# A change to a kernel

A Trainium2 kernel in raw Bass. Each change is traced through the code before it is run; then its result is given, and at the end why.

## The inputs

From the reference program:

~~~python
kernel_name = 'mk_macaron_d1_jaxref_r8_1f7a91'
~~~

The reference program's inputs, by name, type and shape:

~~~text
L0_attn_x: float32 [1, 2048, 128]
L0_attn_in_proj_w: float32 [128, 288]
L0_attn_conv_w: float32 [4, 1, 288]
L0_attn_conv_b: float32 [288]
L0_attn_theta: float32 [1, 1, 32, 4, 4]
L0_attn_decay_slopes: float32 [28]
L0_attn_anchor_slopes: float32 [4]
L0_attn_score_scale: float32 [32]
L0_attn_deriv_logits: float32 [3]
L0_attn_norm_scale: float32 [32]
L0_attn_W_re: float32 [16, 4]
L0_attn_W_im: float32 [16, 4]
L0_attn_out_proj_w: float32 [128, 128]
L0_ffn_gate_w: float32 [8, 128]
L0_ffn_gate_b: float32 [8]
L0_ffn_w1: float32 [8, 512, 128]
L0_ffn_b1: float32 [8, 512]
L0_ffn_w2: float32 [8, 128, 512]
L0_ffn_b2: float32 [8, 128]
~~~

## The kernel

This version passes the check below. Parts that the changes do not touch are left out, as marked.

~~~python
from contextlib import ExitStack
import numpy as np
import concourse.bass as bass
from concourse import mybir
F32 = mybir.dt.float32
BF16 = mybir.dt.bfloat16
I32 = mybir.dt.int32
ALU = mybir.AluOpType
ACT = mybir.ActivationFunctionType
AX = mybir.AxisListType
P = 128
L = 2048
D = 128
NT = L // P
GT = 4
NG = NT // GT
CH = GT * P
E = 8
HID = 512
HC = HID // P
NBLK = NT + E - 1
RING = 4
LEAD = 3
TURNS = (NBLK - LEAD - RING) // RING
K = 32
H = D // K
M = 4
A = 4
CK = 4
PAD = CK - 1
TOTAL = 2 * D + K
EPS = 1e-5
# ... lines 33 to 37 left out
class Steps:
    def __init__(self, engine, semaphore):
        self.engine, self.semaphore, self.count = engine, semaphore, 0
    def did(self, instruction):
        self.count += 1
        instruction.then_inc(self.semaphore, 1)
    def wait(self):
        self.engine.wait_ge(self.semaphore, self.count)
# ... lines 46 to 53 stand in the diff
        def pb(name, shape=(P, 512), dt=F32):
            return ctx.enter_context(nc.psum_tensor(name, list(shape), dt))
        def sem(name):
            return ctx.enter_context(nc.semaphore(name))
# ... lines 58 to 62 left out
        w2_sb = sb("w2_sb", [P, E, HC, D])
        b1_sb = sb("b1_sb", [P, E, HID])
        b2_sb = sb("b2_sb", [P, E, D])
# ... lines 66 to 77 stand in the diff
        wri_sb = sb("wri_sb", [P, 2, M, H])
        wbd_sb = sb("wbd_sb", [P, 2 * M, K, H])
        ow_sb = sb("ow_sb", [P, D])
        ident = sb("ident", [P, P])
        head_mask = sb("head_mask", [P, K])
        before = sb("before", [P, P], BF16)
        ones_b = sb("ones_b", [P, P], BF16)
        first_tile = sb("first_tile", [P, E, NT])
        rev_e = sb("rev_e", [P, E])
        ones_e = sb("ones_e", [P, E])
# ... lines 88 to 102 stand in the diff
        re8 = sb("re8", [P, 4, E])
        mx = sb("mx", [P, NT])
        slot_i = sb("slot_i", [P, NT], I32)
        cmp_b = sb("cmp_b", [1, NBLK, E])
        exp_f = sb("exp_f", [1, NBLK])
        exp_i = sb("exp_i", [1, NBLK], I32)
        xT = sb("xT", [P, PAD + L])
# ... lines 110 to 119 stand in the diff
        cs = sb("cs", [P, M, CH])
        ga, g_sb = hb[:, 0, :], hb[:, 1, :]
        dmx, ygt = hT[:, 0, :], hT[:, 1, :]
        num = sb("num", [P, 2 * M + 1, CH])
        carry = sb("carry", [P, 2 * M + 1, 1])
# ... lines 125 to 131 stand in the diff
        p_b = pb("p_b")
        p_c = pb("p_c")
        p_d = pb("p_d")
        p_y = pb("p_y")
        p_x = pb("p_x")
        p_h, p_ht = (p_a, p_b), (p_c, p_d)
        p_xs, p_ys = (p_x, p_t), (p_y, p_m)
        LOG = p_m[:, 0:P].rearrange("p (n e) -> p n e", e=E)
        RANK = p_m[:, P:2 * P].rearrange("p (e n) -> p e n", e=E)
        TOT = p_m[:, 2 * P:3 * P].rearrange("p (e n) -> p e n", e=E)
        SQS = p_m[:, 3 * P:4 * P]
        s_x = [sem(f"s_x{g}") for g in range(NG)]
# ... lines 144 to 148 left out
        s_rows = [sem(f"s_rows{i}") for i in range(RING)]
# ... lines 150 to 153 left out
        const_ready = sem("const_ready")
        wz_ready = sem("wz_ready")
        wbd_ready = sem("wbd_ready")
        th_ready = sem("th_ready")
        pre_dve = sem("pre_dve")
        pre_act = sem("pre_act")
        xn_ready = sem("xn_ready")
        xt_done = sem("xt_done")
        xT_ready = sem("xT_ready")
# ... lines 163 to 171 left out
        th_done = sem("th_done")
        hT_ready = sem("hT_ready")
# ... lines 174 to 179 stand in the diff
        pw_ready = sem("pw_ready")
        zv_done = sem("zv_done")
        zg_done = sem("zg_done")
        pwp_done = sem("pwp_done")
        pwp_used = sem("pwp_used")
        val_ready = sem("val_ready")
        gate_ready = sem("gate_ready")
        uv_ready = sem("uv_ready")
# ... lines 188 to 196 left out
        dmx_ready = sem("dmx_ready")
# ... lines 198 to 202 left out
        yt_ready = sem("yt_ready")
        o_done = sem("o_done")
# ... lines 205 to 211 stand in the diff
            x_v = x.rearrange("(n p) d -> p n d", p=P)
            out_v = out.rearrange("(n p) d -> p n d", p=P)
            for g in range(NG):
# ... lines 215 to 226 stand in the diff
                sp.dma_start(dst, src).then_inc(s_small, 16)
            sp.wait_ge(const_ready, 1)
            sp.dma_start(sorted_v, zeros[:, :].rearrange("p (a d) -> p a d", a=1).broadcast_to([P, NBLK, D])).then_inc(s_zero, 16)
            sp.dma_start(w1_sb[:, :, :], w1).then_inc(s_w1, 16)
            sp.dma_start(b1_sb[:, :, :].rearrange("p e h -> p (e h)"), b1.broadcast_to([P, E * HID])).then_inc(s_b, 16)
            sp.dma_start(w2_sb[:, :, :, :], w2).then_inc(s_w2, 16)
            sp.dma_start(b2_sb[:, :, :].rearrange("p e d -> p (e d)"), b2.broadcast_to([P, E * D])).then_inc(s_b, 16)
            def blocks(f):
                b0 = NBLK * f
                def load(b, r):
                    sp.dma_start(rows[:, r % RING, :], sorted_v[:, bass.ds(b, 1), :].rearrange("p a d -> p (a d)")).then_inc(s_rows[r % RING], 16)
                def store(b):
                    sp.wait_ge(yb_ready, b + b0 + 1)
                    sp.dma_start(slot_v[:, bass.ds(b, 1), :], res[:, bass.ds(b, 1), :]).then_inc(s_store, 16)
                def turn(b, r):
                    sp.wait_ge(tx_done, b + b0 - RING + 1)
                    load(b, r)
                    if r > RING:
                        store(b - RING - 1)
                sp.wait_ge(s_scat, 16 * NT * (f + 1))
                for b in range(RING):
                    load(b, b)
                for b in range(RING, RING + LEAD):
                    turn(b, b)
                with sp.Fori(0, TURNS) as t:
                    for r in range(RING + LEAD, 2 * RING + LEAD):
                        turn(t * RING + r, r)
                for b in range(NBLK - RING - 1, NBLK):
                    store(b)
            blocks(0)
            blocks(1)
            for g in range(NG):
                sp.wait_ge(x_ready, 2 * NG + g + 1)
                sp.dma_start(out_v[:, GT * g:GT * (g + 1), :], xr[:, GT * g:GT * (g + 1), :]).then_inc(s_out, 16)
            sp.wait_ge(s_out, 16 * NG)
        @block.gpsimd
        def _(pool):
            steps = Steps(pool, pool_step)
            g_ = nc.gpsimd
            g_.memset(zeros[:, :], 0.0).then_inc(const_ready, 1)
# ... lines 267 to 271 left out
            steps.did(g_.memset(first_tile[:, :, :], 1.0))
            steps.did(g_.memset(ones_e[:, :], 1.0))
            steps.did(g_.memset(carry[:, :, :], 0.0))
# ... lines 275 to 282 stand in the diff
            steps.did(g_.affine_select(out=before[:, :], in_=before[:, :], compare_op=ALU.is_ge, fill=0.0, base=-1,
                                       pattern=[[1, P]], channel_multiplier=-1))
            steps.did(g_.memset(first_tile[:, :, 0:1], 0.0))
            steps.then(g_.affine_select(out=head_mask[:, :], in_=head_mask[:, :], compare_op=ALU.is_ge, fill=0.0, base=0,
                                        pattern=[[-H, K]], channel_multiplier=1))
# ... lines 288 to 296 stand in the diff
                                        ns_sb[:, :, :].rearrange("p r (m a) -> p r m a", a=1).broadcast_to([P, 2, M, H]), ALU.mult))
            for i in range(2 * M):
                g_.tensor_tensor(wbd_sb[:, i, :, :],
                                 wri_sb[:, i // M, i % M, :].rearrange("p (a h) -> p a h", a=1).broadcast_to([P, K, H]),
                                 head_mask[:, :].rearrange("p (k a) -> p k a", a=1).broadcast_to([P, K, H]),
                                 ALU.mult).then_inc(wbd_ready, 1)
            def scatter(f):
# ... lines 304 to 306 left out
                for n in range(NT):
                    g_.indirect_dma_start(out=sorted_rows[:, :], out_offset=bass.IndirectOffsetOnAxis(ap=slot_i[:, n:n + 1], axis=0),
                                          in_=xn[:, n, :], in_offset=None).then_inc(s_scat, 16)
            def gather(f):
                pool.wait_ge(s_store, 16 * NBLK * (f + 1))
                if f:
                    pool.wait_ge(x_ready, NG)
# ... lines 314 to 325 left out
            def imag(c):
# ... lines 327 to 331 left out
                g_.tensor_tensor(num[:, M:2 * M, :], sn[:, :, :],
                                 g_sb.rearrange("p (a n) -> p a n", a=1).broadcast_to([P, M, CH]), ALU.mult).then_inc(im_ready, 1)
# ... lines 334 to 343 left out
        def _(act):
            steps = Steps(act, act_step)
            def to_free(q):
                g = q % NG
                act.wait_ge(xt_done, q + 1)
                nc.scalar.copy(xT[:, PAD + CH * g:PAD + CH * (g + 1)], p_t[:, :]).then_inc(xT_ready, 1)
# ... lines 350 to 360 stand in the diff
                    act.wait_ge(tx_done, b + b0 + 1)
                    if r + b0 >= 2:
                        act.wait_ge(h_done, b + b0 - 1)
                    nc.scalar.copy(xsT[:, r % 2, :], p_xs[r % 2][:, 0:P]).then_inc(xsT_ready, 1)
                def relu(b, r):
                    act.wait_ge(th_done, b + b0 + 1)
                    if r + b0 >= 2:
                        act.wait_ge(y_done, b + b0 - 1)
                    nc.scalar.activation(hT[:, r % 2, :], p_ht[r % 2][:, :], ACT.Relu).then_inc(hT_ready, 1)
                copy_x(0, 0)
                copy_x(1, 1)
                for b in range(LEAD):
                    copy_x(b + 2, b + 2)
                    relu(b, b)
                with act.Fori(0, TURNS) as t:
                    for r in range(LEAD, LEAD + RING):
                        copy_x(t * RING + (r + 2), r + 2)
                        relu(t * RING + r, r)
                for b in range(NBLK - RING, NBLK):
# ... lines 380 to 397 stand in the diff
                if c >= 1:
                    act.wait_ge(im_ready, c)
                nc.scalar.activation(sn[:, :, :], vb[:, :, :], ACT.Sin, scale=-TWO_PI).then_inc(sin_ready, 1)
# ... lines 401 to 403 left out
                nc.scalar.activation(cs[:, :, :], ub[:, :, :], ACT.Sin, scale=-TWO_PI, bias=half_pi[:, :]).then_inc(cos_ready, 1)
            def squares(c):
# ... lines 406 to 408 left out
                nc.scalar.activation(sq[:, 0:M, :], num[:, 0:M, :], ACT.Square).then_inc(sq_ready, 1)
                act.wait_ge(dmx_ready, c + 1)
# ... lines 411 to 425 stand in the diff
            mm = nc.tensor.matmul
            pe.wait_ge(const_ready, 2)
            def turn(q):
                pe.wait_ge(xn_ready, GT * (q + 1))
                if q >= 1:
                    pe.wait_ge(xT_ready, q)
                for n in range(GT):
                    last = nc.tensor.transpose(p_t[:, P * n:P * (n + 1)], xn[:, GT * (q % NG) + n, :], ident[:, :])
                last.then_inc(xt_done, 1)
            def logits(q):
                g = q % NG
                pe.wait_ge(xT_ready, q + 1)
                if q >= 2 * NG:
                    pe.wait_ge(slot_ready, 1)
                for n in range(GT * g, GT * (g + 1)):
                    last = mm(LOG[:, n, :], xT[:, PAD + P * n:PAD + P * (n + 1)], gw_sb[:, :], start=True, stop=True)
                last.then_inc(lg_done, 1)
            def ranks(f):
# ... lines 444 to 446 left out
                mm(p_m[:, 2 * P:3 * P], ones_b[:, :], oh_v, start=True, stop=True).then_inc(rank_done, 1)
            def blocks(f):
                b0 = NBLK * f
                def turn_x(b, r):
                    loads = f * ((NBLK - r % RING + RING - 1) // RING) + r // RING + 1
                    pe.wait_ge(s_rows[r % RING], 16 * loads + (b - r) * (16 // RING))
# ... lines 453 to 460 stand in the diff
                    mm(p_h[r % 2][:, :], xsT[:, r % 2, :], w1_sb[:, bass.ds(e, 1), :].rearrange("p a h -> p (a h)"),
                       start=True, stop=True).then_inc(h_done, 1)
                def turn_h(b, r):
                    pe.wait_ge(hb_ready, b + b0 + 1)
                    if r + b0 >= 2:
                        pe.wait_ge(hT_ready, b + b0 - 1)
# ... lines 467 to 474 stand in the diff
                    for j in range(HC):
                        last = mm(p_ys[r % 2][:, 0:P], hT[:, r % 2, P * j:P * (j + 1)],
                                  w2_sb[:, bass.ds(e, 1), j, :].rearrange("p a d -> p (a d)"),
                                  start=(j == 0), stop=(j == HC - 1))
                    last.then_inc(y_done, 1)
                pe.wait_ge(ids_ready, f + 1)
# ... lines 481 to 540 stand in the diff
                    if i == M:
                        pe.wait_ge(im_sums, M * (c + 1))
                    last = mm(p_y[:, :], wbd_sb[:, i, :, :].rearrange("p k h -> p (k h)"), num[:, i, :],
                              start=(i == 0), stop=(i == 2 * M - 1))
                last.then_inc(w_done, 1)
            def square_sums(c):
# ... lines 547 to 549 left out
                for n in range(GT):
                    for i in range(2 * M + 1):
                        last = mm(SQS[:, K * n:K * (n + 1)], sq[:, i, P * n:P * (n + 1)], head_mask[:, :],
                                  start=(i == 0), stop=(i == 2 * M))
                last.then_inc(sq_done, 1)
            def spread_rs(c):
                pe.wait_ge(rs_ready, c + 1)
                if c >= 1:
                    pe.wait_ge(yt_ready, c)
                for n in range(GT):
                    last = spread(p_d[:, P * n:P * (n + 1)], rs[:, n, :, :])
                last.then_inc(rsp_done, 1)
            def outputs(c):
                pe.wait_ge(yt_ready, c + 1)
                if c >= 1:
                    pe.wait_ge(x_ready, NG + c)
                for n in range(GT):
                    last = mm(p_x[:, P * n:P * (n + 1)], ygt[:, P * n:P * (n + 1)], ow_sb[:, :], start=True, stop=True)
                last.then_inc(o_done, 1)
            pe.wait_ge(s_small, N_SMALL)
            for q in range(NG):
                turn(q)
# ... lines 572 to 593 stand in the diff
        def _(dve):
            steps = Steps(dve, dve_step)
            v = nc.vector
            ts, tt, stt = v.tensor_scalar, v.tensor_tensor, v.scalar_tensor_tensor
            def over(ap, n):
                return ap.rearrange("p (a m) -> p a m", a=1).broadcast_to([ap.shape[0], n, ap.shape[1]])
            def each(ap, n):
                return ap.rearrange("p (m a) -> p m a", a=1).broadcast_to([ap.shape[0], ap.shape[1], n])
            def rsqrt(y, a, t):
                steps.then(ts(y.bitcast(I32), a.bitcast(I32), -0.5, RSQRT_SEED, ALU.mult, ALU.add))
                for _ in range(3):
                    steps.then(stt(t, y, -0.5, y, ALU.mult, ALU.mult))
                    steps.then(tt(t, t, a, ALU.mult))
                    steps.then(stt(y, t, 1.5, y, ALU.add, ALU.mult))
            def half_sum(g, f):
# ... lines 609 to 636 stand in the diff
                steps.then(tt(by_token, LOG, over(gb_sb[:, :], NT), ALU.add))
                steps.then(v.tensor_reduce(mx[:, :], by_token, AX.X, ALU.max))
                steps.then(tt(rt[:, 0, :, :], lg[:, :, :], over(mx[:, :], E), ALU.is_equal))
                steps.then(tt(rt[:, 0, :, :], rt[:, 0, :, :], each(rev_e[:, :], NT), ALU.mult))
                steps.then(v.tensor_reduce(mx[:, :], rt[:, 0, :, :].rearrange("p e n -> p n e"), AX.X, ALU.max))
                tt(oh[:, :, :], rt[:, 0, :, :], over(mx[:, :], E), ALU.is_equal).then_inc(oh_ready, 1)
# ... lines 643 to 660 left out
            def blocks(f):
                b0 = NBLK * f
                def add_b1(b, r):
                    e = dve.value_load(exp_i[0:1, bass.ds(b, 1)], min_val=0, max_val=E - 1)
                    dve.wait_ge(h_done, b + b0 + 1)
                    if r + b0 >= 2:
                        dve.wait_ge(th_done, b + b0 - 1)
                    tt(hb[:, r % 2, :], p_h[r % 2][:, :], b1_sb[:, bass.ds(e, 1), :].rearrange("p a h -> p (a h)"),
                       ALU.add).then_inc(hb_ready, 1)
                def add_b2(b, r):
                    e = dve.value_load(exp_i[0:1, bass.ds(b, 1)], min_val=0, max_val=E - 1)
                    dve.wait_ge(y_done, b + b0 + 1)
                    tt(res[:, bass.ds(b, 1), :].rearrange("p a d -> p (a d)"), p_ys[r % 2][:, 0:P],
                       b2_sb[:, bass.ds(e, 1), :].rearrange("p a d -> p (a d)"), ALU.add).then_inc(yb_ready, 1)
                if f == 0:
                    dve.wait_ge(s_b, 32)
                else:
                    dve.wait_ge(s_store, 16 * NBLK)
                add_b1(0, 0)
                for b in range(LEAD):
                    add_b1(b + 1, b + 1)
                    if b:
                        add_b2(b - 1, b - 1)
                with dve.Fori(0, TURNS) as t:
                    for r in range(LEAD, LEAD + RING):
                        add_b1(t * RING + (r + 1), r + 1)
                        add_b2(t * RING + (r - 1), r - 1)
                for b in range(NBLK - RING, NBLK):
                    if b + 1 < NBLK:
                        add_b1(b + 1, b + 1)
                    add_b2(b - 1, b - 1)
# ... lines 692 to 728 stand in the diff
            def envelope(c):
                x_c = val[:, c % 2, :]
                dve.wait_ge(val_ready, c + 1)
                steps.then(ts(ga, x_c, dmix[:, 6:7], dmix[:, 4:5], ALU.mult, ALU.add))
                steps.then(tt(ga, ga, x_c, ALU.mult))
                dve.wait_ge(pwp_done, c + 1)
# ... lines 735 to 737 left out
                stt(g_sb, ga, dmix[:, 3:4], p_c[:, :], ALU.add, ALU.mult).then_inc(g_ready, 1)
                v.tensor_tensor_scan(num[:, 2 * M, :], p_c[:, :], ga, carry[:, 2 * M, :], ALU.add, ALU.bypass).then_inc(pwp_used, 1)
# ... lines 740 to 742 left out
                ts(dmx, num[:, 2 * M, :], 1e-4, None, ALU.max).then_inc(dmx_ready, 1)
            def running_sums(c):
# ... lines 745 to 749 left out
                tt(num[:, 0:M, :], cs[:, :, :], over(g_sb, M), ALU.mult).then_inc(re_ready, 1)
                dve.wait_ge(re_ready, c + 1)
                for m in range(M):
                    v.tensor_tensor_scan(num[:, m, :], num[:, m, :], num[:, m, :], carry[:, m, :], ALU.add, ALU.bypass).then_inc(re_sums, 1)
                dve.wait_ge(im_ready, c + 1)
                for m in range(M, 2 * M):
                    v.tensor_tensor_scan(num[:, m, :], num[:, m, :], num[:, m, :], carry[:, m, :], ALU.add, ALU.bypass).then_inc(im_sums, 1)
# ... lines 757 to 759 left out
            def scale(c):
# ... lines 761 to 765 left out
                v.tensor_copy(rs[:, :, :, :].rearrange("p n k h -> p (n k) h"), each(nw[:, 1, :], H)).then_inc(rs_ready, 1)
            def gated(c):
                dve.wait_ge(rsp_done, c + 1)
# ... lines 769 to 791 stand in the diff
            for c in range(NG):
                running_sums(c)
# ... lines 794 to 804 stand in the diff
                half_sum(g, 1)
def kernel(**inputs):
    import concourse.bacc as _bacc
# ... lines 808 to 814 stand in the diff
        "gate_b": a["ffn_gate_b"].reshape(1, E),
        "w1": a["ffn_w1"].transpose(2, 0, 1),
        "b1": a["ffn_b1"].reshape(1, E * HID),
# ... lines 818 to 828 stand in the diff
        "out_w": a["attn_out_proj_w"],
# ... lines 830 to 838 left out
~~~

## The check

Each version is built for the chip and then run in the instruction-level simulator with its race detector on. The run must end, and the outputs must be finite and agree with the reference within bounds. A version can fail by a data race, a semaphore race, a deadlock, NaN or inf, wrong values, a read of memory that it has not written, or a refusal by the build. The simulator fills memory that was never written with NaN and refuses most reads of bytes that still belong to an earlier tile.

## Change 1, to the kernel above

~~~diff
--- before.py
+++ after.py
@@ -46,8 +46,8 @@
     def then(self, instruction):
         self.did(instruction)
         self.wait()
-def build(nc, x, gate_w, gate_b, w1, b1, w2, b2, in_w, conv_w, conv_b, theta, slopes, score_scale,
-          deriv, norm_scale, w_reim, out_w, out):
+def build(nc, x, gate_w, gate_b, w1, b1, w2, b2, in_w, conv_w, conv_b, theta, score_par, deriv,
+          norm_scale, w_reim, out_w, out):
     with ExitStack() as ctx:
         def sb(name, shape, dt=F32):
             return ctx.enter_context(nc.sbuf_tensor(name, shape, dt))
@@ -66,12 +66,10 @@
         gw_sb = sb("gw_sb", [P, E])
         gb_sb = sb("gb_sb", [P, E])
         inw_sb = sb("inw_sb", [P, TOTAL])
-        cw_sb = sb("cw_sb", [P, CK, TOTAL])
-        cbs_sb = sb("cbs_sb", [P, K])
+        cw_sb = sb("cw_sb", [P, CK, 2 * D])
         cbv_sb = sb("cbv_sb", [P, 2])
         th_sb = sb("th_sb", [P, M])
-        sl_sb = sb("sl_sb", [P, K])
-        ss_sb = sb("ss_sb", [P, K])
+        sp_sb = sb("sp_sb", [P, CK + 3])
         dl_sb = sb("dl_sb", [P, 3])
         dmix = sb("dmix", [P, 8])
         ns_sb = sb("ns_sb", [P, 2, M])
@@ -88,15 +86,18 @@
         blk_no = sb("blk_no", [1, NBLK])
         zeros = sb("zeros", [P, D])
         half_pi = sb("half_pi", [P, 1])
-        dist = sb("dist", [P, NT, K])
-        tw = sb("tw", [P, NT, K])
+        expand = sb("expand", [P, P])
+        pos = sb("pos", [P, CH])
+        tw = sb("tw", [P, CH])
+        anchor = sb("anchor", [P, 4])
+        head_i = sb("head_i", [P, 1], I32)
         xr = sb("xr", [P, NT, D])
         xn = sb("xn", [P, NT, D])
         yg = sb("yg", [P, NT, D])
         rows = sb("rows", [P, RING, D])
         res = sb("res", [P, NBLK, D])
-        st = sb("st", [P, GT, 6])
-        ln = sb("ln", [P, 8, GT])
+        st = sb("st", [P, NT, 6])
+        ln = sb("ln", [P, 8, NT])
         lg = sb("lg", [P, E, NT])
         oh = sb("oh", [P, E, NT], BF16)
         rt = sb("rt", [P, 2, E, NT])
@@ -110,10 +111,11 @@
         xsT = sb("xsT", [P, 2, P])
         hb = sb("hb", [P, 2, HID])
         hT = sb("hT", [P, 2, HID])
-        sx = sb("sx", [P, NT, K])
-        pw = yg[:, :, :].rearrange("p n (k h) -> p n k h", h=H)
+        zs = sb("zs", [P, PAD + CH])
+        sx = sb("sx", [P, CH])
+        pw = sb("pw", [P, CH])
         val = sb("val", [P, 2, CH])
-        gate = sb("gate", [P, 2, CH])
+        gate = sb("gate", [P, 3, CH])
         ub = sb("ub", [P, M, CH])
         vb = sb("vb", [P, M, CH])
         sn = res[:, 0:NT, :].rearrange("p n d -> p (n d)").rearrange("p (m t) -> p m t", m=M)
@@ -125,7 +127,7 @@
         sq = sb("sq", [P, 2 * M + 1, CH])
         nw = sb("nw", [P, 4, P])
         rs = sb("rs", [P, GT, K, H])
-        ln1 = sb("ln1", [P, 5, K])
+        ln1 = sb("ln1", [P, 5])
         p_t = pb("p_t")
         p_m = pb("p_m")
         p_a = pb("p_a")
@@ -174,6 +176,7 @@
         y_done = sem("y_done")
         yb_ready = sem("yb_ready")
         x_ready = sem("x_ready")
+        zs_ready = sem("zs_ready")
         s_done = sem("s_done")
         sx_ready = sem("sx_ready")
         ex_ready = sem("ex_ready")
@@ -205,7 +208,7 @@
         dve_step = sem("dve_step")
         pool_step = sem("pool_step")
         act_step = sem("act_step")
-        N_SMALL = 14 * 16
+        N_SMALL = 12 * 16
         block = ctx.enter_context(nc.Block())
         @block.sync
         def _(sp):
@@ -215,12 +218,10 @@
                 sp.dma_start(xr[:, GT * g:GT * (g + 1), :], x_v[:, GT * g:GT * (g + 1), :]).then_inc(s_x[g], 16)
             for dst, src in ((gw_sb[:, :], gate_w), (gb_sb[:, :], gate_b.broadcast_to([P, E])),
                              (inw_sb[:, :], in_w),
-                             (cw_sb[:, :, :].rearrange("p a b -> p (a b)"), conv_w.broadcast_to([P, CK * TOTAL])),
-                             (cbs_sb[:, :], conv_b[:, 2 * D:TOTAL].broadcast_to([P, K])),
+                             (cw_sb[:, :, :].rearrange("p a b -> p (a b)"), conv_w.broadcast_to([P, CK * 2 * D])),
                              (cbv_sb[:, 0:1], conv_b[:, 0:D].rearrange("a p -> p a")),
                              (cbv_sb[:, 1:2], conv_b[:, D:2 * D].rearrange("a p -> p a")),
-                             (th_sb[:, :], theta), (sl_sb[:, :], slopes.broadcast_to([P, K])),
-                             (ss_sb[:, :], score_scale.broadcast_to([P, K])),
+                             (th_sb[:, :], theta), (sp_sb[:, :], score_par),
                              (dl_sb[:, :], deriv.broadcast_to([P, 3])),
                              (ns_sb[:, :, :], norm_scale), (wri_sb[:, :, :, :], w_reim),
                              (ow_sb[:, :], out_w)):
@@ -275,8 +276,8 @@
             steps.did(g_.memset(xT[:, 0:PAD], 0.0))
             steps.did(g_.iota(rev_e[:, :], pattern=[[-1, E]], base=E, channel_multiplier=0, allow_small_or_imprecise_dtypes=True))
             steps.did(g_.iota(blk_no[:, :], pattern=[[1, NBLK]], base=0, channel_multiplier=0, allow_small_or_imprecise_dtypes=True))
-            steps.did(g_.iota(dist[:, :, 0:K - A], pattern=[[-P, NT], [0, K - A]], base=L - 1, channel_multiplier=-1, allow_small_or_imprecise_dtypes=True))
-            steps.did(g_.iota(dist[:, :, K - A:K], pattern=[[P, NT], [0, A]], base=0, channel_multiplier=1, allow_small_or_imprecise_dtypes=True))
+            steps.did(g_.iota(head_i[:, :], pattern=[[0, 1]], base=0, channel_multiplier=1))
+            steps.did(g_.memset(expand[:, :], 1.0))
             steps.wait()
             steps.did(g_.affine_select(out=ident[:, :], in_=ident[:, :], compare_op=ALU.not_equal, fill=1.0, base=0,
                                        pattern=[[-1, P]], channel_multiplier=1))
@@ -288,9 +289,14 @@
             g_.affine_select(out=head_mask[:, :], in_=head_mask[:, :], compare_op=ALU.is_ge, fill=0.0, base=H - 1,
                              pattern=[[H, K]], channel_multiplier=-1).then_inc(const_ready, 1)
             pool.wait_ge(const_ready, 2)
+            for c in range(NG):
+                e = expand[K * c:K * (c + 1), :]
+                steps.then(g_.iota(pos[K * c:K * (c + 1), :], pattern=[[1, CH]], base=CH * c, channel_multiplier=0, allow_small_or_imprecise_dtypes=True))
+                steps.then(g_.affine_select(out=e, in_=e, compare_op=ALU.is_ge, fill=0.0, base=0, pattern=[[1, P]], channel_multiplier=-H))
+                steps.then(g_.affine_select(out=e, in_=e, compare_op=ALU.is_ge, fill=0.0, base=H - 1, pattern=[[-1, P]], channel_multiplier=H))
             pool.wait_ge(s_small, N_SMALL)
             g_.tensor_tensor(cw_sb[:, :, :], cw_sb[:, :, :],
-                             inw_sb[:, :].rearrange("p (a n) -> p a n", a=1).broadcast_to([P, CK, TOTAL]),
+                             inw_sb[:, 0:2 * D].rearrange("p (a n) -> p a n", a=1).broadcast_to([P, CK, 2 * D]),
                              ALU.mult).then_inc(wz_ready, 1)
             g_.tensor_scalar(th_sb[:, :], th_sb[:, :], float(1 / (2 * np.pi)), 0.0, ALU.mult, ALU.add).then_inc(th_ready, 1)
             steps.then(g_.tensor_tensor(wri_sb[:, :, :, :], wri_sb[:, :, :, :],
@@ -350,11 +356,11 @@
             for g in range(NG):
                 to_free(g)
             act.wait_ge(pre_dve, 1)
-            nc.scalar.activation(ln1[:, 1, :], ln1[:, 0, :], ACT.Exp, scale=-1.0).then_inc(pre_act, 1)
+            nc.scalar.activation(ln1[:, 1:2], ln1[:, 0:1], ACT.Exp, scale=-1.0).then_inc(pre_act, 1)
             act.wait_ge(pre_dve, 2)
             nc.scalar.activation(dl_sb[:, :], dl_sb[:, :], ACT.Exp).then_inc(pre_act, 1)
             act.wait_ge(pre_dve, 3)
-            nc.scalar.activation(tw[:, :, :], dist[:, :, :], ACT.Exp).then_inc(pre_act, 1)
+            nc.scalar.activation(tw[:, :], pos[:, :], ACT.Exp, scale=ln1[:, 0:1]).then_inc(pre_act, 1)
             def blocks(f):
                 b0 = NBLK * f
                 def copy_x(b, r):
@@ -380,18 +386,17 @@
                     if b + 2 < NBLK:
                         copy_x(b + 2, b + 2)
                     relu(b, b)
-            blocks(0)
-            for g in range(NG):
-                to_free(NG + g)
-            act.wait_ge(sx_ready, 1)
-            nc.scalar.activation(sx[:, :, :], sx[:, :, :], ACT.Exp).then_inc(ex_ready, 1)
-            def front(c):
+            def values(c):
+                act.wait_ge(zv_done, c + 1)
+                if c >= 2:
+                    act.wait_ge(uv_ready, 2 * M * (c - 1))
+                    act.wait_ge(dmx_ready, c - 1)
+                nc.scalar.activation(val[:, c % 2, :], p_a[:, :], ACT.Identity, bias=cbv_sb[:, 0:1]).then_inc(val_ready, 1)
+            def gates(c):
                 act.wait_ge(zg_done, c + 1)
-                if c >= 2:
-                    act.wait_ge(yt_ready, c - 1)
-                nc.scalar.activation(gate[:, c % 2, :], p_b[:, :], ACT.Silu, bias=cbv_sb[:, 1:2]).then_inc(gate_ready, 1)
-                act.wait_ge(zv_done, c + 1)
-                nc.scalar.activation(val[:, c % 2, :], p_a[:, :], ACT.Identity, bias=cbv_sb[:, 0:1]).then_inc(val_ready, 1)
+                if c >= 3:
+                    act.wait_ge(yt_ready, c - 2)
+                nc.scalar.activation(gate[:, c % 3, :], p_b[:, :], ACT.Silu, bias=cbv_sb[:, 1:2]).then_inc(gate_ready, 1)
             def trig(c):
                 act.wait_ge(r_ready, c + 1)
                 nc.scalar.activation(ub[:, :, :], vb[:, :, :], ACT.Abs).then_inc(abs_ready, 1)
@@ -411,15 +416,31 @@
                 nc.scalar.activation(sq[:, 2 * M, :], dmx, ACT.Square, scale=float(np.sqrt(EPS / S_DIV / H))).then_inc(sq_ready, 1)
                 act.wait_ge(im_sums, M * (c + 1))
                 nc.scalar.activation(sq[:, M:2 * M, :], num[:, M:2 * M, :], ACT.Square).then_inc(sq_ready, 1)
-            front(0)
+            blocks(0)
+            to_free(NG)
+            to_free(NG + 1)
+            values(0)
+            to_free(NG + 2)
+            values(1)
+            to_free(NG + 3)
+            act.wait_ge(s_done, 1)
+            nc.scalar.copy(zs[:, 0:PAD], p_y[:, 0:PAD]).then_inc(zs_ready, 1)
+            nc.scalar.copy(zs[:, PAD:PAD + CH], p_x[:, :]).then_inc(zs_ready, 1)
+            act.wait_ge(sx_ready, 1)
+            nc.scalar.activation(sx[:, :], sx[:, :], ACT.Exp).then_inc(ex_ready, 1)
+            gates(0)
             trig(0)
+            gates(1)
             for c in range(NG):
-                if c + 1 < NG:
-                    front(c + 1)
                 squares(c)
                 if c + 1 < NG:
                     trig(c + 1)
-                to_free(2 * NG + c)
+                if c >= 1:
+                    to_free(2 * NG + c - 1)
+                if c + 2 < NG:
+                    values(c + 2)
+                    gates(c + 2)
+            to_free(3 * NG - 1)
             blocks(1)
         @block.tensor
         def _(pe):
@@ -453,8 +474,9 @@
                     if r + b0 >= 2:
                         pe.wait_ge(xsT_ready, b + b0 - 1)
                     nc.tensor.transpose(p_xs[r % 2][:, 0:P], rows[:, r % RING, :], ident[:, :]).then_inc(tx_done, 1)
-                def hidden(b, r):
-                    e = pe.value_load(exp_i[0:1, bass.ds(b, 1)], min_val=0, max_val=E - 1)
+                def expert(b):
+                    return pe.value_load(exp_i[0:1, bass.ds(b, 1)], min_val=0, max_val=E - 1)
+                def hidden(b, r, e):
                     pe.wait_ge(xsT_ready, b + b0 + 1)
                     if r + b0 >= 2:
                         pe.wait_ge(hb_ready, b + b0 - 1)
@@ -467,8 +489,7 @@
                     for j in range(HC):
                         last = nc.tensor.transpose(p_ht[r % 2][:, P * j:P * (j + 1)], hb[:, r % 2, P * j:P * (j + 1)], ident[:, :])
                     last.then_inc(th_done, 1)
-                def expert_out(b, r):
-                    e = pe.value_load(exp_i[0:1, bass.ds(b, 1)], min_val=0, max_val=E - 1)
+                def expert_out(b, r, e):
                     pe.wait_ge(hT_ready, b + b0 + 1)
                     if r + b0 >= 2:
                         pe.wait_ge(yb_ready, b + b0 - 1)
@@ -481,60 +502,64 @@
                 turn_x(0, 0)
                 turn_x(1, 1)
                 pe.wait_ge(s_w1, 16)
-                hidden(0, 0)
+                hidden(0, 0, expert(0))
                 pe.wait_ge(s_w2, 16)
                 for b in range(LEAD):
+                    e_h = expert(b + 1)
                     turn_x(b + 2, b + 2)
-                    hidden(b + 1, b + 1)
+                    hidden(b + 1, b + 1, e_h)
+                    if b:
+                        e_y = expert(b - 1)
                     turn_h(b, b)
                     if b:
-                        expert_out(b - 1, b - 1)
+                        expert_out(b - 1, b - 1, e_y)
                 with pe.Fori(0, TURNS) as t:
                     for r in range(LEAD, LEAD + RING):
+                        e_h = expert(t * RING + (r + 1))
                         turn_x(t * RING + (r + 2), r + 2)
-                        hidden(t * RING + (r + 1), r + 1)
+                        hidden(t * RING + (r + 1), r + 1, e_h)
+                        e_y = expert(t * RING + (r - 1))
                         turn_h(t * RING + r, r)
-                        expert_out(t * RING + (r - 1), r - 1)
+                        expert_out(t * RING + (r - 1), r - 1, e_y)
                 for b in range(NBLK - RING, NBLK):
+                    if b + 1 < NBLK:
+                        e_h = expert(b + 1)
                     if b + 2 < NBLK:
                         turn_x(b + 2, b + 2)
                     if b + 1 < NBLK:
-                        hidden(b + 1, b + 1)
+                        hidden(b + 1, b + 1, e_h)
+                    e_y = expert(b - 1)
                     turn_h(b, b)
-                    expert_out(b - 1, b - 1)
-                expert_out(NBLK - 1, NBLK - 1)
+                    expert_out(b - 1, b - 1, e_y)
+                expert_out(NBLK - 1, NBLK - 1, expert(NBLK - 1))
             def scores():
-                pe.wait_ge(wz_ready, 1)
-                for n in range(NT):
-                    for j in range(CK):
-                        last = mm(p_x[:, K * n:K * (n + 1)], xT[:, P * n + j:P * n + j + P], cw_sb[:, j, 2 * D:TOTAL],
-                                  start=(j == 0), stop=(j == CK - 1))
+                for c in range(NG):
+                    mm(p_x[K * c:K * (c + 1), :], inw_sb[:, 2 * D:TOTAL], xT[:, PAD + CH * c:PAD + CH * (c + 1)], start=True, stop=True)
+                    last = mm(p_y[K * c:K * (c + 1), 0:PAD], inw_sb[:, 2 * D:TOTAL], xT[:, CH * c:CH * c + PAD], start=True, stop=True)
                 last.then_inc(s_done, 1)
-            def project(c):
+            def project_values(c):
+                if c >= 1:
+                    pe.wait_ge(val_ready, c)
+                for j in range(CK):
+                    last = mm(p_a[:, :], cw_sb[:, j, 0:D], xT[:, CH * c + j:CH * c + j + CH], start=(j == 0), stop=(j == CK - 1))
+                last.then_inc(zv_done, 1)
+            def project_gates(c):
                 if c >= 1:
                     pe.wait_ge(gate_ready, c)
                 for j in range(CK):
                     last = mm(p_b[:, :], cw_sb[:, j, D:2 * D], xT[:, CH * c + j:CH * c + j + CH], start=(j == 0), stop=(j == CK - 1))
                 last.then_inc(zg_done, 1)
-                if c >= 1:
-                    pe.wait_ge(val_ready, c)
-                for j in range(CK):
-                    last = mm(p_a[:, :], cw_sb[:, j, 0:D], xT[:, CH * c + j:CH * c + j + CH], start=(j == 0), stop=(j == CK - 1))
-                last.then_inc(zv_done, 1)
             def spread(dst, src):
                 return nc.tensor.transpose(dst, src.rearrange("p k h -> p (k h)"), ident[:, :])
             def weights(c):
-                pe.wait_ge(pw_ready, GT * (c + 1))
+                pe.wait_ge(pw_ready, 1)
                 if c >= 1:
                     pe.wait_ge(pwp_used, c)
-                for n in range(GT):
-                    last = spread(p_c[:, P * n:P * (n + 1)], pw[:, GT * c + n, :, :])
-                last.then_inc(pwp_done, 1)
+                rows_c = slice(K * c, K * (c + 1))
+                mm(p_c[:, :], expand[rows_c, :], pw[rows_c, :], start=True, stop=True).then_inc(pwp_done, 1)
             def heads(c):
                 if c >= 1:
                     pe.wait_ge(yt_ready, c)
-                else:
-                    pe.wait_ge(wbd_ready, 2 * M)
                 for i in range(2 * M):
                     if i == 0:
                         pe.wait_ge(re_sums, M * (c + 1))
@@ -572,22 +597,37 @@
                 logits(q)
             ranks(0)
             blocks(0)
-            for q in range(NG, 2 * NG):
-                turn(q)
+            turn(NG)
+            turn(NG + 1)
+            pe.wait_ge(wbd_ready, 2 * M)
+            pe.wait_ge(xT_ready, NG + 1)
+            project_values(0)
+            turn(NG + 2)
+            pe.wait_ge(xT_ready, NG + 2)
+            project_values(1)
+            turn(NG + 3)
             pe.wait_ge(xT_ready, 2 * NG)
             scores()
-            project(0)
+            project_gates(0)
             weights(0)
+            project_gates(1)
+            weights(1)
             for c in range(NG):
-                if c + 1 < NG:
-                    project(c + 1)
-                    weights(c + 1)
                 heads(c)
                 square_sums(c)
+                if c >= 1:
+                    turn(2 * NG + c - 1)
+                if c + 2 < NG:
+                    project_values(c + 2)
+                    project_gates(c + 2)
                 spread_rs(c)
+                if c + 2 < NG:
+                    weights(c + 2)
+                if c >= 1:
+                    logits(2 * NG + c - 1)
                 outputs(c)
-                turn(2 * NG + c)
-                logits(2 * NG + c)
+            turn(3 * NG - 1)
+            logits(3 * NG - 1)
             ranks(1)
             blocks(1)
         @block.vector
@@ -609,28 +649,31 @@
                 dve.wait_ge(s_gat[g], 16 * GT * (f + 1))
                 t = slice(GT * g, GT * (g + 1))
                 stt(xr[:, t, :], yg[:, t, :], 0.5, xr[:, t, :], ALU.mult, ALU.add).then_inc(x_ready, 1)
-            def norm(q):
-                g = q % NG
-                for n in range(GT):
-                    steps.did(v.bn_stats(st[:, n, :], xr[:, GT * g + n, :]))
+            def norm(q, n0, nt):
+                tiles = slice(0, nt)
+                for n in range(nt):
+                    if q == 0 and n % GT == 0:
+                        dve.wait_ge(s_x[n // GT], 16)
+                    steps.did(v.bn_stats(st[:, n, :], xr[:, n0 + n, :]))
                 steps.wait()
-                steps.did(tt(ln[:, 0, :], st[:, :, 1], st[:, :, 4], ALU.subtract))
-                steps.did(tt(ln[:, 1, :], st[:, :, 1], st[:, :, 4], ALU.add))
-                steps.then(tt(ln[:, 2, :], st[:, :, 2], st[:, :, 5], ALU.add))
-                steps.did(stt(ln[:, 3, :], ln[:, 0, :], 0.25, ln[:, 0, :], ALU.mult, ALU.mult))
-                steps.then(ts(ln[:, 4, :], ln[:, 1, :], 0.5, None, ALU.mult))
-                steps.then(stt(ln[:, 5, :], ln[:, 2, :], 1.0 / D, ln[:, 3, :], ALU.mult, ALU.add))
-                steps.then(ts(ln[:, 5, :], ln[:, 5, :], EPS, None, ALU.add))
-                rsqrt(ln[:, 6, :], ln[:, 5, :], ln[:, 7, :])
+                steps.did(tt(ln[:, 0, tiles], st[:, tiles, 1], st[:, tiles, 4], ALU.subtract))
+                steps.did(tt(ln[:, 1, tiles], st[:, tiles, 1], st[:, tiles, 4], ALU.add))
+                steps.did(tt(ln[:, 2, tiles], st[:, tiles, 2], st[:, tiles, 5], ALU.add))
+                steps.wait()
+                steps.did(stt(ln[:, 3, tiles], ln[:, 0, tiles], 0.25, ln[:, 0, tiles], ALU.mult, ALU.mult))
+                steps.did(ts(ln[:, 4, tiles], ln[:, 1, tiles], 0.5, None, ALU.mult))
+                steps.then(ts(ln[:, 5, tiles], ln[:, 2, tiles], 1.0 / D, EPS, ALU.mult, ALU.add))
+                steps.then(tt(ln[:, 5, tiles], ln[:, 5, tiles], ln[:, 3, tiles], ALU.add))
+                rsqrt(ln[:, 6, tiles], ln[:, 5, tiles], ln[:, 7, tiles])
                 if q == NG:
                     dve.wait_ge(s_scat, 16 * NT)
                     dve.wait_ge(xt_done, NG)
                 if q >= 2 * NG:
                     dve.wait_ge(xt_done, 2 * NG)
-                for n in range(GT):
-                    ts(xn[:, GT * g + n, :], xr[:, GT * g + n, :], ln[:, 4, n:n + 1], ln[:, 6, n:n + 1],
+                for n in range(nt):
+                    ts(xn[:, n0 + n, :], xr[:, n0 + n, :], ln[:, 4, n:n + 1], ln[:, 6, n:n + 1],
                        ALU.subtract, ALU.mult).then_inc(xn_ready, 1)
-                dve.wait_ge(xn_ready, GT * (q + 1))
+                dve.wait_ge(xn_ready, GT * q + nt)
             def route(f):
                 dve.wait_ge(lg_done, NG * (f + 1))
                 by_token = lg[:, :, :].rearrange("p e n -> p n e")
@@ -692,37 +735,43 @@
                 add_b2(NBLK - 1, NBLK - 1)
             def prelude():
                 dve.wait_ge(s_small, N_SMALL)
-                dve.wait_ge(const_ready, 2)
-                ts(ln1[:, 0, :].bitcast(I32), sl_sb[:, :].bitcast(I32), 0x7FFFFFFF, None, ALU.bitwise_and).then_inc(pre_dve, 1)
+                dve.wait_ge(wbd_ready, 2 * M)
+                slope = sp_sb[:, CK + 2:CK + 3]
+                ts(ln1[:, 0:1].bitcast(I32), slope.bitcast(I32), 0x7FFFFFFF, None, ALU.bitwise_and).then_inc(pre_dve, 1)
                 steps.then(v.tensor_reduce(dmix[:, 0:1], dl_sb[:, :], AX.X, ALU.max))
                 ts(dl_sb[:, :], dl_sb[:, :], dmix[:, 0:1], None, ALU.subtract).then_inc(pre_dve, 1)
+                steps.then(ts(head_i[:, :], head_i[:, :], K - 1, None, ALU.bitwise_and))
+                steps.then(ts(anchor[:, 0:1], head_i[:, :], float(K - A), None, ALU.is_ge))
+                steps.did(ts(anchor[:, 1:2], anchor[:, 0:1], 2.0, -1.0, ALU.mult, ALU.add))
+                steps.then(ts(anchor[:, 2:3], anchor[:, 0:1], -float(L - 1), float(L - 1), ALU.mult, ALU.add))
+                steps.did(ts(pos[:, :], pos[:, :], anchor[:, 1:2], anchor[:, 2:3], ALU.mult, ALU.add))
                 dve.wait_ge(pre_act, 1)
-                steps.then(ts(ln1[:, 2, :], ln1[:, 1, :], 2.0, None, ALU.add))
-                steps.then(v.reciprocal(ln1[:, 2, :], ln1[:, 2, :]))
-                steps.then(tt(ln1[:, 1, :], ln1[:, 1, :], ln1[:, 2, :], ALU.mult))
-                steps.then(tt(ln1[:, 2, :], ln1[:, 1, :], ln1[:, 1, :], ALU.mult))
-                steps.then(ts(ln1[:, 3, :], ln1[:, 2, :], 1.0 / 15, None, ALU.mult))
+                steps.then(ts(ln1[:, 2:3], ln1[:, 1:2], 2.0, None, ALU.add))
+                steps.then(v.reciprocal(ln1[:, 2:3], ln1[:, 2:3]))
+                steps.then(tt(ln1[:, 1:2], ln1[:, 1:2], ln1[:, 2:3], ALU.mult))
+                steps.then(tt(ln1[:, 2:3], ln1[:, 1:2], ln1[:, 1:2], ALU.mult))
+                steps.then(ts(ln1[:, 3:4], ln1[:, 2:3], 1.0 / 15, None, ALU.mult))
                 for n in range(13, 1, -2):
-                    steps.then(stt(ln1[:, 3, :], ln1[:, 3, :], 1.0 / n, ln1[:, 2, :], ALU.add, ALU.mult))
-                steps.then(stt(ln1[:, 3, :], ln1[:, 3, :], 1.0, ln1[:, 1, :], ALU.add, ALU.mult))
-                steps.then(ts(ln1[:, 4, :], sl_sb[:, :], 0.0, None, ALU.max))
-                steps.then(stt(ln1[:, 0, :], ln1[:, 3, :], 2.0, ln1[:, 4, :], ALU.mult, ALU.add))
-                steps.then(ts(ln1[:, 0, :], ln1[:, 0, :], -1.0, None, ALU.mult))
-                tt(dist[:, :, :], dist[:, :, :], over(ln1[:, 0, :], NT), ALU.mult).then_inc(pre_dve, 1)
+                    steps.then(stt(ln1[:, 3:4], ln1[:, 3:4], 1.0 / n, ln1[:, 2:3], ALU.add, ALU.mult))
+                steps.then(stt(ln1[:, 3:4], ln1[:, 3:4], 1.0, ln1[:, 1:2], ALU.add, ALU.mult))
+                steps.then(ts(ln1[:, 4:5], slope, 0.0, None, ALU.max))
+                stt(ln1[:, 0:1], ln1[:, 3:4], -2.0, ln1[:, 4:5], ALU.mult, ALU.subtract).then_inc(pre_dve, 1)
                 dve.wait_ge(pre_act, 2)
                 steps.then(v.tensor_reduce(dmix[:, 1:2], dl_sb[:, :], AX.X, ALU.add))
                 steps.then(v.reciprocal(dmix[:, 2:3], dmix[:, 1:2]))
                 steps.then(ts(dmix[:, 3:6], dl_sb[:, :], dmix[:, 2:3], None, ALU.mult))
                 steps.then(ts(dmix[:, 6:7], dmix[:, 5:6], -1.0, None, ALU.mult))
             def score_weights():
-                dve.wait_ge(s_done, 1)
-                steps.then(tt(sx[:, :, :], p_x[:, :].rearrange("p (n k) -> p n k", k=K), over(cbs_sb[:, :], NT), ALU.add))
-                steps.then(tt(sx[:, :, :], sx[:, :, :], over(ss_sb[:, :], NT), ALU.mult))
-                ts(sx[:, :, :], sx[:, :, :], -20.0, 20.0, ALU.max, ALU.min).then_inc(sx_ready, 1)
+                tap = lambda j: sp_sb[:, j:j + 1]
+                dve.wait_ge(zs_ready, 2)
+                steps.then(ts(sx[:, :], zs[:, PAD:PAD + CH], tap(CK - 1), sp_sb[:, CK:CK + 1], ALU.mult, ALU.add))
+                for j in range(CK - 1):
+                    steps.then(stt(sx[:, :], zs[:, j:j + CH], tap(j), sx[:, :], ALU.mult, ALU.add))
+                steps.then(ts(sx[:, :], sx[:, :], sp_sb[:, CK + 1:CK + 2], -20.0, ALU.mult, ALU.max))
+                ts(sx[:, :], sx[:, :], 20.0, None, ALU.min).then_inc(sx_ready, 1)
                 dve.wait_ge(ex_ready, 1)
                 dve.wait_ge(pre_act, 3)
-                for n in range(NT):
-                    tt(pw[:, n, :, :], each(sx[:, n, :], H), each(tw[:, n, :], H), ALU.mult).then_inc(pw_ready, 1)
+                tt(pw[:, :], sx[:, :], tw[:, :], ALU.mult).then_inc(pw_ready, 1)
             def reduce_phase(c):
                 dve.wait_ge(uv_ready, 2 * M * (c + 1))
                 stt(vb[:, :, :], vb[:, :, :], ROUND, ub[:, :, :], ALU.subtract, ALU.subtract).then_inc(r_ready, 1)
@@ -769,23 +818,21 @@
                 dve.wait_ge(gate_ready, c + 1)
                 if c >= 1:
                     dve.wait_ge(o_done, c)
-                steps.then(tt(ygt, gate[:, c % 2, :], p_d[:, :], ALU.mult))
+                steps.then(tt(ygt, gate[:, c % 3, :], p_d[:, :], ALU.mult))
                 dve.wait_ge(w_done, c + 1)
                 tt(ygt, ygt, p_y[:, :], ALU.mult).then_inc(yt_ready, 1)
             def add_heads(c):
                 dve.wait_ge(o_done, c + 1)
                 t = slice(GT * c, GT * (c + 1))
                 tt(xr[:, t, :], xr[:, t, :], p_x[:, :].rearrange("p (n d) -> p n d", d=D), ALU.add).then_inc(x_ready, 1)
-            for g in range(NG):
-                dve.wait_ge(s_x[g], 16)
-                norm(g)
+            norm(0, 0, NT)
             route(0)
             prelude()
             blocks(0)
             for g in range(NG):
                 half_sum(g, 0)
                 dve.wait_ge(x_ready, g + 1)
-                norm(NG + g)
+                norm(NG + g, GT * g, GT)
             score_weights()
             reduce_phase(0)
             envelope(0)
@@ -794,11 +841,15 @@
                 if c + 1 < NG:
                     reduce_phase(c + 1)
                     envelope(c + 1)
+                if c >= 1:
+                    add_heads(c - 1)
+                    dve.wait_ge(x_ready, NG + c)
+                    norm(2 * NG + c - 1, GT * (c - 1), GT)
                 scale(c)
                 gated(c)
-                add_heads(c)
-                dve.wait_ge(x_ready, NG + c + 1)
-                norm(2 * NG + c)
+            add_heads(NG - 1)
+            dve.wait_ge(x_ready, 2 * NG)
+            norm(3 * NG - 1, GT * (NG - 1), GT)
             route(1)
             blocks(1)
             for g in range(NG):
@@ -808,7 +859,10 @@
     from concourse.bass_utils import run_bass_kernel_spmd as _run
     a = {k.removeprefix("L0_"): np.asarray(v) for k, v in inputs.items()}
     wri = np.stack([a["attn_W_re"].reshape(H, M, H), a["attn_W_im"].reshape(H, M, H)], axis=1)
+    slopes = np.concatenate([a["attn_decay_slopes"], a["attn_anchor_slopes"]])
     ns = a["attn_norm_scale"].reshape(2, H, M).transpose(1, 0, 2)
+    heads = np.concatenate([a["attn_conv_w"].reshape(CK, TOTAL)[:, 2 * D:], a["attn_conv_b"][None, 2 * D:],
+                            a["attn_score_scale"][None], slopes[None]]).T
     arrays = {
         "x": a["attn_x"].reshape(L, D),
         "gate_w": a["ffn_gate_w"].T,
@@ -818,11 +872,10 @@
         "w2": a["ffn_w2"].reshape(E, D, HC, P).transpose(3, 0, 2, 1),
         "b2": a["ffn_b2"].reshape(1, E * D),
         "in_w": a["attn_in_proj_w"],
-        "conv_w": a["attn_conv_w"].reshape(1, CK * TOTAL),
+        "conv_w": a["attn_conv_w"].reshape(CK, TOTAL)[:, :2 * D].reshape(1, CK * 2 * D),
         "conv_b": a["attn_conv_b"].reshape(1, TOTAL),
         "theta": a["attn_theta"].reshape(K * H, M),
-        "slopes": np.concatenate([a["attn_decay_slopes"], a["attn_anchor_slopes"]]).reshape(1, K),
-        "score_scale": a["attn_score_scale"].reshape(1, K),
+        "score_par": np.broadcast_to(heads, (NG, K, CK + 3)).reshape(P, CK + 3),
         "deriv": a["attn_deriv_logits"].reshape(1, 3),
         "norm_scale": np.broadcast_to(ns, (K, H, 2, M)).reshape(P, 2, M),
         "w_reim": np.broadcast_to(wri, (K, H, 2, M, H)).reshape(P, 2, M, H),
~~~

### Trace

1. The diff, in order.
 - `build` signature: `slopes` and `score_scale` become `score_par`.
 - Tiles: `cw_sb` loses its score columns. `cbs_sb`, `sl_sb`, `ss_sb` and `dist` go; `sp_sb`, `expand`, `pos`, `anchor`, `head_i`, `zs` and `pw` come. `gate` gets 3 slots, `st`/`ln` hold 16 tiles, and `ln1` is `[P, 5]`.
 - Semaphore `zs_ready` is added; `N_SMALL` is 12*16.
 - Pool: iotas and selects for `pos`, `expand`, `head_i`.
 - ACT: `front` splits into `values`/`gates`, with a new order and copies of `p_y`/`p_x` into `zs`.
 - PE: expert loads move earlier; `scores`, `project_*`, `weights` and the main order change.
 - DVE: `norm(q, n0, nt)`, `prelude`, `score_weights`, `gate[c % 3]`, and `add_heads`/`norm` one chunk late.
 - Host: packing of `score_par` and `conv_w`.

2. Do the load counts still agree? The list holds gw, gb, inw, cw, two cbv, th, sp, dl, ns, wri and ow: 12 DMAs, 192 increments. The host stacks 4 taps, bias, scale and slope to `(7, K)`, transposes, and repeats NG times, so partition 32c+k holds head k. Columns 0-3, 4, 5 and 6 match `tap(j)`, `CK`, `CK+1` and `CK+2`.

3. Space. Bytes per partition: expert weights and biases 53248, with `w1_sb` taken as 16384 from its load (its declaration is left out). Small loads 5440 give 58688. wri through ones_e 6464: 65152. blk_no through head_i 5236: 70388. xr/xn/yg 24576, rows 2048, res 11776: 108788. st through rt 2688: 111476. re8 through exp_i 1176: 112652. xT 8204, xsT/hb/hT 9216: 130072. zs, sx, pw 6156; val, gate 10240; ub, vb, cs 24576: 171044. num, carry, sq 36900; nw, rs, ln1 4116: 212060. The Trainium skill's SBUF page leaves about 208 KiB, 212992. Padding small tiles to 32 bytes adds roughly 230. It fits by a few hundred bytes unless lines 58-62 hold another sizeable tile, a thin margin.

4. Are `pos` and `expand` right? For rows 32c.., `expand` keeps column i where `i - 4p >= 0` and `3 - i + 4p >= 0`, hence i//4 = p. `pos` is 512c+t. `head_i & 31` gives the head and `>= 28` marks anchors. Others get `-pos + 2047`, anchors keep `pos`, which matches the old `dist`. Each step waits before its reader. `pos` is finished before the third `pre_dve`, because later `steps.then` waits include its count. `ln1[:, 0:1]` becomes -2·series - max(slope,0), the negated old softplus, and serves as ACT's scale.

5. Does a consumer lose `cw_sb`'s wait? The removed line is `pe.wait_ge(wz_ready, 1)`. PE now takes `wbd_ready, 2 * M` before `project_values(0)`. The `wbd` instructions follow the `cw_sb` multiply on Pool. The Trainium skill's GPSIMD page says each core begins the next instruction after finishing its share, and completion needs all eight cores, so eight completions cover the earlier multiply. The same wait covers `expand`.

6. `scores`: for c=0..3, stationary 128x32 and moving 128x512 go to `p_x` partitions 32c, a legal column tile. `p_y[.., 0:3]` receives the previous three tokens; c=0 reads the zeroed pad. All four quadrants are written before ACT reads `[:, 0:PAD]`. `zs[:, j:j+512]` is z[t+j-3], the old tap order. MATMULs complete in order, so one `s_done` covers all eight. `heads(0)` cannot overwrite `p_y` early: `re_sums` follows `envelope(0)`, which needs `pwp_done`, `pw_ready` and `zs_ready, 2`.

7. `weights(c)`: both operands start at partition 32c, 96 included, which the TensorE page allows. The output is `pw[i//4, t]`. Successive row tiles share bank `p_c`, but `pwp_used, c` separates them.

8. Opening order. ACT runs to_free(4), (5), values(0), (6), values(1), (7). PE runs turn 4, 5, project_values(0), turn 6, project_values(1), turn 7. Chunk 0 reads xT columns 0..514 while to_free(5) writes from 515. Chunk 1 reads 512..1026 while to_free(6) writes from 1027. `xT_ready` 5 and 6 precede the reads. turn(7) needs `xT_ready` 7, and values(0) ahead of it needs only zv_done 1. Next come scores, exp, gates(0), trig(0). PE's project_gates(1) needs gate_ready 1, issued before trig(0); weights(1) needs pwp_used 1 from envelope(0). No cycle.

9. Loop c=0: project_values(2) needs val_ready 2 and project_gates(2) gate_ready 2, both posted before ACT's loop. values(2) overwrites slot 0 after uv_ready 8 and dmx_ready 1, its Pool and DVE readers.
 c=1: DVE envelope(2) needs pwp_done 3, from weights(2) after spread_rs(0), released by scale(0). add_heads(0) and norm(8) then raise xn_ready to 36 before scale(1), which turn(8) needs. outputs(1) takes x_ready 5 from add_heads(0). gates(3) reuses slot 0 after yt_ready 1.
 c=3 and tail: add_heads(2) and norm(10), then add_heads(3), x_ready 8, norm(11), xn_ready 48; lg_done reaches 8 for `route(1)`.

10. Could early `to_free(2*NG+c-1)` destroy xT still needed? to_free(8) follows turn(8), after projections 0 and 1. to_free(9) follows project 2, issued at c=0. to_free(10) follows project 3, issued at c=1. Each `xt_done` is behind the readers on PE.

11. Bank `p_m` holds LOG and SQS. At c=1, could logits(8) write while DVE reads SQS? PE issues it after spread_rs(1), whose `rs_ready, 2` follows the SQS reading in `scale(1)`. The next square_sums comes after logits on PE. No overlap.

12. `norm(0, 0, 16)` waits each `s_x` at n=0,4,8,12 and raises xn_ready to 16; `GT * q + nt` is 16, then 20. Its variance is M2/128 + EPS + d²/4, unchanged. The earlier expert loads remain behind `ids_ready`, and each value is bound before its use, in the last loop too.

13. Weighing. No fault was met. The riskiest accesses are PE's read of `cw_sb`, closed by `pe.wait_ge(wbd_ready, 2 * M)`, and the early LOG writes, closed by `rs_ready`. The space margin and left-out waits remain as doubt. The forecast is a pass.

Verdict before the run: it passes the check (chance of passing: 80 in 100).

### Result

The version passed the check.

## Why change 1 passed

A near version failed with a data race:

~~~text
RaceCondition: Serialization hazard (Pool instruction with Q7 core 2 writing SBUF partitions 32-47 then Pool instruction with Q7 core 0 writing SBUF partitions 32-47): the earlier instruction is Pool instruction #19 and engine Pool is only synchronized with Pool instructions through #4 when the current instruction issues; two Q7 cores both reading, or both writing, the same 16 SBUF partitions at the same time can corrupt data and hang the Pool engine (seen on trn2 hardware). Make the Pool engine wait for the earlier instruction's completion before it issues the current one.
Earlier instruction:
[cut]
~~~

From that version to this one:

~~~diff
--- before.py
+++ after.py
@@ -279,6 +279,4 @@
             steps.did(g_.iota(head_i[:, :], pattern=[[0, 1]], base=0, channel_multiplier=1))
             steps.did(g_.memset(expand[:, :], 1.0))
-            for c in range(NG):
-                steps.did(g_.iota(pos[K * c:K * (c + 1), :], pattern=[[1, CH]], base=CH * c, channel_multiplier=0, allow_small_or_imprecise_dtypes=True))
             steps.wait()
             steps.did(g_.affine_select(out=ident[:, :], in_=ident[:, :], compare_op=ALU.not_equal, fill=1.0, base=0,
@@ -287,15 +285,14 @@
                                        pattern=[[1, P]], channel_multiplier=-1))
             steps.did(g_.memset(first_tile[:, :, 0:1], 0.0))
-            for c in range(NG):
-                e = expand[K * c:K * (c + 1), :]
-                steps.did(g_.affine_select(out=e, in_=e, compare_op=ALU.is_ge, fill=0.0, base=0, pattern=[[1, P]], channel_multiplier=-H))
             steps.then(g_.affine_select(out=head_mask[:, :], in_=head_mask[:, :], compare_op=ALU.is_ge, fill=0.0, base=0,
                                         pattern=[[-H, K]], channel_multiplier=1))
-            for c in range(NG):
-                e = expand[K * c:K * (c + 1), :]
-                steps.then(g_.affine_select(out=e, in_=e, compare_op=ALU.is_ge, fill=0.0, base=H - 1, pattern=[[-1, P]], channel_multiplier=H))
             g_.affine_select(out=head_mask[:, :], in_=head_mask[:, :], compare_op=ALU.is_ge, fill=0.0, base=H - 1,
                              pattern=[[H, K]], channel_multiplier=-1).then_inc(const_ready, 1)
             pool.wait_ge(const_ready, 2)
+            for c in range(NG):
+                e = expand[K * c:K * (c + 1), :]
+                steps.then(g_.iota(pos[K * c:K * (c + 1), :], pattern=[[1, CH]], base=CH * c, channel_multiplier=0, allow_small_or_imprecise_dtypes=True))
+                steps.then(g_.affine_select(out=e, in_=e, compare_op=ALU.is_ge, fill=0.0, base=0, pattern=[[1, P]], channel_multiplier=-H))
+                steps.then(g_.affine_select(out=e, in_=e, compare_op=ALU.is_ge, fill=0.0, base=H - 1, pattern=[[-1, P]], channel_multiplier=H))
             pool.wait_ge(s_small, N_SMALL)
             g_.tensor_tensor(cw_sb[:, :, :], cw_sb[:, :, :],
@@ -564,6 +561,4 @@
                 if c >= 1:
                     pe.wait_ge(yt_ready, c)
-                else:
-                    pe.wait_ge(wbd_ready, 2 * M)
                 for i in range(2 * M):
                     if i == 0:
@@ -605,5 +600,5 @@
             turn(NG)
             turn(NG + 1)
-            pe.wait_ge(wz_ready, 1)
+            pe.wait_ge(wbd_ready, 2 * M)
             pe.wait_ge(xT_ready, NG + 1)
             project_values(0)
@@ -741,5 +736,5 @@
             def prelude():
                 dve.wait_ge(s_small, N_SMALL)
-                dve.wait_ge(const_ready, 2)
+                dve.wait_ge(wbd_ready, 2 * M)
                 slope = sp_sb[:, CK + 2:CK + 3]
                 ts(ln1[:, 0:1].bitcast(I32), slope.bitcast(I32), 0x7FFFFFFF, None, ALU.bitwise_and).then_inc(pre_dve, 1)
~~~

The riskiest place is the Pool set-up of `pos` and `expand`, whose slices start at partitions 0, 32, 64 and 96. Q7 cores are counted from an operand's start partition. `memset(expand[:, :], 1.0)` therefore has core 2 write partitions 32-47, while the slice for `c = 1` has core 0 write them. Queue order does not hold one core back for another; the Trainium skill's GPSIMD page says consecutive Pool instructions are no barrier, and the message gives the two-writer rule.

The near version issued the `pos` iotas with `steps.did`, ahead of `steps.wait()`. Its message reports core 2 then core 0 writing partitions 32-47, with Pool synchronized only through #4 while the earlier instruction is #19. The cut message does not name the pair; the later one is likely the `c = 1` iota, and #19 a full-width write such as that memset.

Here the slices come after `steps.wait()`, the `steps.then` on `head_mask` and `pool.wait_ge(const_ready, 2)`, and each slice instruction is itself a `steps.then`. Every earlier write is complete when the core assignment changes, and again before the full-width `cw_sb` multiply. Since `pos` and `expand` now finish later, `prelude` and PE wait for `wbd_ready, 2 * M`, which comes after them on Pool.

On a chip. No chip run of this version is shown, and a pass in the simulator leaves that open.

The trace in hindsight. The forecast was right. The real risk was only partly closed: step 4 says "Each step waits before its reader", which covers data order but not two cores writing the same 16 partitions. Step 5 used the per-core rule for `wbd_ready`, yet did not apply it to slices starting at 32, 64 and 96.

Recounted: 212060 bytes in step 3, under the page's about 208 KiB before padding; the 36, 5 and 8 of step 9 also hold. Step 3 rests on left-out lines for `w1_sb` and any further tile, and its padding is a guess; the build settles that it fits. Step 11 places the SQS read inside `scale`, whose lines are left out; the simulator reported no conflict there.

To carry over. When Pool work on full-width tiles is joined by slices that start at another partition, map the Q7 cores from each operand's start and check for a completion wait wherever a different core writes the same 16 partitions.
